# Moving the all-masked-row fallback term out of the head of each PSUM accumulation, with the DVE, Pool and PE hand-offs around it

A Trainium2 kernel in raw Bass, reviewed for correctness before it was run.

## The reference

~~~python
import numpy as np
import jax
import jax.numpy as jnp
def _softmax(x, axis=-1):
    return jax.nn.softmax(x, axis=axis)
def _gelu(x):
    return jax.nn.gelu(x, approximate=True)
def _silu(x):
    return jax.nn.silu(x)
def _sigmoid(x):
    return jax.nn.sigmoid(x)
def _layernorm(x, axis=-1, eps=1e-05):
    m = jnp.mean(x, axis=axis, keepdims=True)
    v = jnp.var(x, axis=axis, keepdims=True)
    return (x - m) / jnp.sqrt(v + eps)
def _scatter_add(tgt, idx, src, axis=0):
    return tgt.at[idx].add(src)
def _segment_sum(src, seg, n):
    return jax.ops.segment_sum(src, seg, n)
kernel_name = 'mk_adj_preln_d1_adj_r2_2b2e38'
def setup_inputs(seed: int=0):
    np.random.seed(seed)
    _w = jnp.asarray
    def _rec_inputs():
        import jax
        import jax.numpy as jnp
        _gk = jax.random.key(seed)
        x = -0.0002928 + 1 * jax.random.normal(jax.random.fold_in(_gk, 1), (4096, 256), jnp.float32)
        _a = jax.random.bernoulli(jax.random.fold_in(_gk, 2), 0.00390625, (4096, 4096))
        adj = _a.astype(jnp.int32)
        return (x, adj)
    x, adj = _rec_inputs()
    def _L0_gnn_setup():
        import jax, jax.numpy as jnp
        import numpy as np
        N = 4096
        IN_F = 256
        OUT_F = 256
        ALPHA = 0.2
        key = jax.random.key(seed)
        k1, k2, k3, k4, k5 = jax.random.split(key, 5)
        inp = jax.random.normal(k1, (N, IN_F), dtype=jnp.float32)
        adj = jax.random.randint(k2, (N, N), 0, 2, dtype=jnp.int32)
        W1 = jax.random.normal(k3, (IN_F, OUT_F), dtype=jnp.float32) * (1.0 / np.sqrt(IN_F))
        b1 = jnp.zeros((OUT_F,), dtype=jnp.float32)
        a = jax.random.normal(k4, (2 * OUT_F,), dtype=jnp.float32) * (1.0 / np.sqrt(2 * OUT_F))
        a1 = a[:OUT_F]
        a2 = a[OUT_F:]
        b2 = jnp.zeros((), dtype=jnp.float32)
        return {'inp': inp, 'adj': adj, 'W1': W1, 'b1': b1, 'a1': a1, 'a2': a2, 'b2': b2}
    _L0_gnn_all = _L0_gnn_setup()
    _L0_gnn_in = {k: v for k, v in _L0_gnn_all.items() if k in ('W1', 'b1', 'a1', 'a2', 'b2')}
    del _L0_gnn_all
    return {'x': x, 'adj': adj, 'L0_gnn_W1': _L0_gnn_in['W1'], 'L0_gnn_b1': _L0_gnn_in['b1'], 'L0_gnn_a1': _L0_gnn_in['a1'], 'L0_gnn_a2': _L0_gnn_in['a2'], 'L0_gnn_b2': _L0_gnn_in['b2']}
def reference(x, adj, L0_gnn_W1, L0_gnn_b1, L0_gnn_a1, L0_gnn_a2, L0_gnn_b2):
    import jax
    import jax.numpy as jnp
    def _L0_gnn_ref(inp, adj, W1, b1, a1, a2, b2):
        import jax, jax.numpy as jnp
        import numpy as np
        N = 4096
        IN_F = 256
        OUT_F = 256
        ALPHA = 0.2
        h = inp @ W1 + b1
        e = jax.nn.leaky_relu((h @ a1)[:, None] + (h @ a2)[None, :] + b2, ALPHA)
        attention = jnp.where(adj > 0, e, jnp.float32(-1000000000000.0))
        attention = jax.nn.softmax(attention, axis=1)
        h_prime = attention @ h
        return jax.nn.elu(h_prime)
    h = jnp.maximum(_layernorm(x, axis=-1), 0.0)
    x = x + _L0_gnn_ref(h, adj, L0_gnn_W1, L0_gnn_b1, L0_gnn_a1, L0_gnn_a2, L0_gnn_b2)
    return x
_drawn_inputs = setup_inputs
def setup_inputs(seed=0):
    import zlib
    import numpy as np
    out = dict(_drawn_inputs(seed))
    spreads = {'L0_gnn_b1': (0.0, 0.1)}
    factors = {}
    for name, (base, spread) in spreads.items():
        noise = np.random.default_rng([zlib.crc32(name.encode()), seed]).standard_normal(out[name].shape)
        drawn = base * np.exp(spread * noise) if base else spread * noise
        out[name] = jnp.asarray(drawn.astype(out[name].dtype))
    for name, factor in factors.items():
        out[name] = (out[name] * factor).astype(out[name].dtype)
    return out
~~~

## The kernel before

This version passed the check below.

~~~python
from contextlib import ExitStack
import concourse.bass as bass
from concourse import mybir
P = 128
N = 4096
F = 256
KC = F // P
TILES = N // P
BANKS = 8
CW = BANKS * P
CHUNKS = N // CW
PAIRS = TILES // 2
SLOTS = 4
ROUNDS = PAIRS // SLOTS
GT = 4
GROUPS = TILES // GT
NORM_ACT = 2
HW = F + 2
EPS = 1e-5
SLOPE = 0.2
TOP = 70.0
HALF = 4
TINY = 2.0 ** -100
EARLY = 6 * GT
FIRST_ROUND, LAST_ROUND = 0, ROUNDS - 1
def pair_no(ic, r, c):
    return ic * PAIRS + r * SLOTS + c
def source(r, c):
    return r * (2 * SLOTS) + 2 * c
def ahead(ic, r, c, k):
    if c + k < SLOTS:
        return ic, r, c + k
    if r is LAST_ROUND:
        return ic + 1, 0, c + k - SLOTS
    return ic, r + 1, c + k - SLOTS
def at_least(n, least):
    return not isinstance(n, int) or n >= least
def build(nc, adj_t, x, W1, vectors, out):
    fp32, fp32r, i32 = mybir.dt.float32, mybir.dt.float32r, mybir.dt.int32
    ALU, ACT, AX = mybir.AluOpType, mybir.ActivationFunctionType, mybir.AxisListType
    ds = bass.ds
    x_v = x.rearrange("(t p) f -> p t f", p=P)
    out_v = out.rearrange("(t p) f -> p t f", p=P)
    ctx = ExitStack()
    with ctx:
        def sb(name, shape, dt=fp32):
            return ctx.enter_context(nc.sbuf_tensor(name, shape, dt))
        def over(name, shape, dt, host, skip=0):
            return nc.alloc_sbuf_tensor_at(name, shape, dt, offset=nc.lookup_mloc(host).addr + skip)
        def sem(name):
            return ctx.enter_context(nc.semaphore(name))
        hp_hi = sb("hp_hi", [P, TILES, HW], fp32r)
        hp_lo = sb("hp_lo", [P, TILES, HW], fp32r)
        h_raw = over("h_raw", [P, TILES, HW], fp32, hp_lo)
        R = sb("R", [P, N])
        adj_s = sb("adj_s", [P, SLOTS, 2, CW], i32)
        adj_w = adj_s[:, :, :, :].bitcast(fp32)
        w_hi = sb("w_hi", [P, SLOTS, 2, CW], fp32r)
        w_lo = sb("w_lo", [P, SLOTS, 2, CW], fp32r)
        y = sb("y", [P, BANKS, HW])
        e_s = sb("e_s", [P, HALF, F])
        o_s = sb("o_s", [P, BANKS, F])
        x_s = over("x_s", [P, TILES, F], fp32, w_lo)
        xn = over("xn", [P, 2, GT, F], fp32, w_hi, 2 * 2 * CW * 4)
        hnT = over("hnT", [P, 2, KC, GT * P], fp32r, w_hi, 3 * 2 * CW * 4)
        hnT_lo = over("hnT_lo", [P, 2, KC, GT * P], fp32r, w_hi, 2 * CW * 4)
        junk = over("junk", [P, 6, F], fp32, y)
        s1rep = over("s1rep", [P, 2, GT, P], fp32, e_s)
        hsrep = over("hsrep", [P, KC, P], fp32, o_s)
        vec = over("vec", [P, 3 * F + 1], fp32, o_s, KC * P * 4)
        W_lo = over("W_lo", [P, KC, HW], fp32r, o_s, KC * P * 4 + (3 * F + 8) * 4)
        W1x = over("W1x", [P, KC, HW], fp32, y, 6 * F * 4)
        x_end = adj_w[:, 0, :, :].rearrange("p s (b f) -> p (s b) f", f=F)
        e_end = y
        W_hi = sb("W_hi", [P, KC, HW], fp32r)
        b1x = sb("b1x", [P, HW])
        w1a1 = sb("w1a1", [P, KC])
        ident = sb("ident", [P, P])
        ones = sb("ones", [P, P])
        stats = sb("stats", [P, GROUPS, GT, 6])
        mom = sb("mom", [P, GROUPS, 4, GT])
        mean = sb("mean", [P, TILES])
        var = sb("var", [P, TILES])
        std = sb("std", [P, TILES])
        rstd = sb("rstd", [P, TILES])
        shift = sb("shift", [P, TILES])
        eps = sb("eps", [P, 1])
        ba = sb("ba", [P, 2])
        hs = sb("hs", [P, KC, GROUPS])
        hsum = sb("hsum", [P, KC])
        h_sum = sb("h_sum", [P, HW])
        h_tiny = sb("h_tiny", [P, HW], fp32r)
        ones64 = sb("ones64", [P, P], fp32r)
        gm = sb("gm", [P, 8])
        p = sb("p", [P, TILES])
        u = sb("u", [P, TILES])
        s2 = sb("s2", [P, TILES])
        cr = sb("cr", [P, TILES])
        cp = sb("cp", [P, TILES])
        rden = sb("rden", [P, BANKS])
        ps = ctx.enter_context(nc.psum_tensor("ps", [P, BANKS, 512], fp32))
        H0, S0 = 2, 6
        x_in = [sem(f"x_in{g}") for g in range(GROUPS)]
        w_in = sem("w_in")
        vec_in = sem("vec_in")
        adj_in = [sem(f"adj_in{s}") for s in range(SLOTS)]
        pool_c = sem("pool_c")
        pool_l = sem("pool_l")
        stat_ready = sem("stat_ready")
        rstd_ready = sem("rstd_ready")
        w1x_ready = sem("w1x_ready")
        g3_ready = sem("g3_ready")
        dve_c = sem("dve_c")
        const_ready = sem("const_ready")
        s1_ready = sem("s1_ready")
        var_ready = sem("var_ready")
        std_ready = sem("std_ready")
        xn_act = sem("xn_act")
        xn_ready = sem("xn_ready")
        tp_ready = sem("tp_ready")
        hn_ready = sem("hn_ready")
        hn_lo_ready = sem("hn_lo_ready")
        h_ready = sem("h_ready")
        h_kept = sem("h_kept")
        s_ready = sem("s_ready")
        s_kept = sem("s_kept")
        hsrep_ready = sem("hsrep_ready")
        hsum_ps = sem("hsum_ps")
        pmax_ready = sem("pmax_ready")
        pmaxT_ready = sem("pmaxT_ready")
        g1_ready = sem("g1_ready")
        g_ps = sem("g_ps")
        g_ready = sem("g_ready")
        c_ready = sem("c_ready")
        p_ready = sem("p_ready")
        u_ready = sem("u_ready")
        R_ready = sem("R_ready")
        ones_col = sem("ones_col")
        tiny_ready = sem("tiny_ready")
        prep_done = sem("prep_done")
        eps_ready = sem("eps_ready")
        hp_tile = sem("hp_tile")
        dve_y = sem("dve_y")
        dve_o = sem("dve_o")
        hp_first = sem("hp_first")
        hp_whole = sem("hp_whole")
        hp_pair = sem("hp_pair")
        hp_ready = sem("hp_ready")
        signed = sem("signed")
        masked = sem("masked")
        hi_ready = sem("hi_ready")
        lo_ready = sem("lo_ready")
        pe_done = sem("pe_done")
        bank_done = sem("bank_done")
        evacuated = sem("evacuated")
        y_ready = sem("y_ready")
        e_ready = sem("e_ready")
        xo_in = sem("xo_in")
        x_end_in = sem("x_end_in")
        summed = sem("summed")
        rd_end = sem("rd_end")
        e_end_ready = sem("e_end_ready")
        em_end = sem("em_end")
        elu_end = sem("elu_end")
        o_end = sem("o_end")
        o_last = sem("o_last")
        stored = sem("stored")
        stored_end = sem("stored_end")
        block = ctx.enter_context(nc.Block())
        @block.sync
        def _(sp):
            def load_nodes(g):
                sp.dma_start(x_s[:, g * GT:(g + 1) * GT, :], x_v[:, g * GT:(g + 1) * GT, :]).then_inc(x_in[g], 16)
            def load_adj(n, s):
                sp.dma_start(adj_s[:, s, :, :], adj_t[ds(n, 1), :, :, :].rearrange("a p s c -> p (a s) c"))\
                    .then_inc(adj_in[s], 16)
            def load_x(ic):
                sp.dma_start(o_s[:, :, :], x_v[:, ds(ic * BANKS, BANKS), :]).then_inc(xo_in, 16)
            def store(ic, hf):
                sp.wait_ge(summed, ic * 2 + hf + 2)
                sp.dma_start(out_v[:, ds(ic * BANKS + hf * HALF, HALF), :], o_s[:, hf * HALF:(hf + 1) * HALF, :])\
                    .then_inc(stored, 16)
            for g in range(GROUPS):
                load_nodes(g)
                if g == 3:
                    load_adj(0, 0)
            for s in range(1, SLOTS):
                load_adj(s, s)
            def chunk(ic, first=False, last=False):
                for r in range(ROUNDS):
                    for s in range(SLOTS):
                        n = pair_no(ic, r, s)
                        if not (last and r == LAST_ROUND):
                            sp.wait_ge(lo_ready, n + 1)
                            load_adj(n + SLOTS, s)
                        if not first and r in (2, 3) and s == 0:
                            store(ic - 1, r - 2)
                        if not last and (r, s) == (3, 3):
                            if not first:
                                sp.wait_ge(stored, ic * 32)
                            load_x(ic)
                        if last and (r, s) == (3, 0):
                            sp.wait_ge(lo_ready, n + 1)
                            sp.dma_start(x_end, x_v[:, (CHUNKS - 1) * BANKS:CHUNKS * BANKS, :]).then_inc(x_end_in, 16)
            chunk(0, first=True)
            with sp.Fori(1, CHUNKS - 1) as ic:
                chunk(ic)
            chunk(CHUNKS - 1, last=True)
            for ib in range(BANKS):
                if ib < BANKS - 1:
                    sp.wait_ge(o_end, ib + 1)
                else:
                    sp.wait_ge(o_last, 1)
                sp.dma_start(out_v[:, (CHUNKS - 1) * BANKS + ib, :], x_end[:, ib, :]).then_inc(stored_end, 16)
            sp.wait_ge(stored, (CHUNKS - 1) * 32)
            sp.wait_ge(stored_end, BANKS * 16)
        @block.gpsimd
        def _(pool):
            pool.memset(ones[:, :], 1.0).then_inc(pool_c, 1)
            pool.memset(ident[:, :], 0.0).then_inc(pool_c, 1)
            pool.wait_ge(pool_c, 2)
            pool.affine_select(out=ident[:, :], in_=ident[:, :], compare_op=ALU.not_equal, fill=1.0, base=0,
                               pattern=[[-1, P]], channel_multiplier=1).then_inc(pool_c, 1)
            links = [0]
            def link(ins):
                links[0] += 1
                ins.then_inc(pool_l, 1)
                pool.wait_ge(pool_l, links[0])
            def moments(g):
                pool.wait_ge(stat_ready, g + 1)
                st, mo = stats[:, g, :, :], mom[:, g, :, :]
                pool.tensor_tensor(mo[:, 0, :], st[:, :, 1], st[:, :, 4], ALU.add)
                pool.tensor_tensor(mo[:, 1, :], st[:, :, 1], st[:, :, 4], ALU.subtract)
                link(pool.tensor_tensor(mo[:, 2, :], st[:, :, 2], st[:, :, 5], ALU.add))
                pool.tensor_scalar(mean[:, g * GT:(g + 1) * GT], mo[:, 0, :], 0.5, None, ALU.mult)
                pool.tensor_tensor(mo[:, 3, :], mo[:, 1, :], mo[:, 1, :], ALU.mult)
                link(pool.tensor_scalar(mo[:, 2, :], mo[:, 2, :], 4.0 / F, None, ALU.mult))
                pool.tensor_tensor(var[:, g * GT:(g + 1) * GT], mo[:, 3, :], mo[:, 2, :], ALU.add).then_inc(var_ready, 1)
            def exponents(g):
                tiles = slice(g * GT, (g + 1) * GT)
                pool.wait_ge(h_kept, 2 * (g + 1))
                pool.tensor_scalar(cr[:, tiles], h_raw[:, tiles, F + 1], gm[:, 3:4], TOP, ALU.add, ALU.min)
                pool.tensor_copy(s2[:, tiles], h_raw[:, tiles, F])
                pool.tensor_scalar(cp[:, tiles], h_raw[:, tiles, F], -(1 - SLOPE), TOP, ALU.mult, ALU.min).then_inc(c_ready, 1)
            for g in range(4):
                moments(g)
            pool.wait_ge(g3_ready, 1)
            for g in range(GROUPS):
                if g + 4 < GROUPS:
                    moments(g + 4)
                exponents(g)
            pool.wait_ge(x_end_in, 16)
            for ib in range(BANKS - 1):
                o = x_end[:, ib, :]
                pool.wait_ge(elu_end, ib + 1)
                pool.tensor_tensor(o, e_end[:, ib, 0:F], o, ALU.add).then_inc(o_end, 1)
        @block.scalar
        def _(act):
            act.dma_start(W1x[:, :, 0:F], W1.rearrange("(c p) f -> p c f", p=P)).then_inc(w_in, 16)
            act.dma_start(vec[:, :], vectors.partition_broadcast(P)).then_inc(vec_in, 16)
            def root(g):
                act.wait_ge(var_ready, g + 1)
                act.activation(std[:, g * GT:(g + 1) * GT], var[:, g * GT:(g + 1) * GT], ACT.Sqrt,
                               scale=0.25, bias=eps[:, 0:1]).then_inc(std_ready, 1)
            def normalise(g):
                act.wait_ge(rstd_ready, g + 1)
                if g >= 2:
                    act.wait_ge(tp_ready, KC * (g - 1))
                for t in range(NORM_ACT):
                    tile = g * GT + t
                    last = act.activation(xn[:, g % 2, t, :], x_s[:, tile, :], ACT.Identity,
                                          scale=rstd[:, tile:tile + 1], bias=shift[:, tile:tile + 1])
                last.then_inc(xn_act, 1)
            def relu_T(g):
                if g >= 2:
                    act.wait_ge(h_ready, 2 * (g - 1))
                for kc in range(KC):
                    act.wait_ge(tp_ready, KC * g + kc + 1)
                    act.activation(hnT[:, g % 2, kc, :], ps[:, kc, :], ACT.Relu,
                                   accum_out=hs[:, kc, g:g + 1]).then_inc(hn_ready, 1)
            def repeat_s1(g):
                if g >= 2:
                    act.wait_ge(s_ready, g - 1)
                act.wait_ge(c_ready, g + 1)
                act.activation(s1rep[:, g % 2, :, :],
                               cr[:, g * GT:(g + 1) * GT].unsqueeze(2).broadcast_to([P, GT, P]),
                               ACT.Copy).then_inc(s1_ready, 1)
            def keep_s(g):
                act.wait_ge(s_ready, g + 1)
                act.activation(R[:, g * GT * P:(g + 1) * GT * P], ps[:, S0 + g % 2, :], ACT.Copy).then_inc(s_kept, 1)
            def exp_R(ic):
                part = R[:, ds(ic * CW, CW)]
                act.activation(part, part, ACT.Exp).then_inc(R_ready, 1)
            def sign(ic, r, c):
                act.wait_ge(adj_in[c], (ic * ROUNDS + r + 1) * 16)
                act.activation(adj_w[:, c, :, :], adj_s[:, c, :, :], ACT.Sign).then_inc(signed, 1)
            def high(ic, r, c):
                n = pair_no(ic, r, c)
                act.wait_ge(masked, n + 1)
                if at_least(n, SLOTS):
                    act.wait_ge(pe_done, n - SLOTS + 1)
                act.activation(w_hi[:, c, :, :], adj_w[:, c, :, :], ACT.Relu).then_inc(hi_ready, 1)
            act.preload_act_table(ACT.Sqrt)
            act.wait_ge(eps_ready, 1)
            root(0)
            normalise(0)
            root(1)
            normalise(1)
            relu_T(0)
            sign(0, 0, 0)
            for g in range(GROUPS):
                if g + 1 < GROUPS:
                    relu_T(g + 1)
                if g == 0:
                    root(2)
                if g + 2 < GROUPS:
                    normalise(g + 2)
                if g + 3 < GROUPS:
                    root(g + 3)
                if g >= 1:
                    repeat_s1(g - 1)
                if g == 6:
                    act.wait_ge(c_ready, EARLY // GT)
                    act.activation(p[:, 0:EARLY], cp[:, 0:EARLY], ACT.Exp).then_inc(p_ready, 1)
                    act.wait_ge(s_kept, CW // (GT * P))
                    exp_R(0)
                if g >= 2:
                    keep_s(g - 2)
                if g == 7:
                    high(0, 0, 0)
                if g == 2:
                    sign(0, 0, 1)
            repeat_s1(GROUPS - 1)
            act.activation(p[:, EARLY:TILES], cp[:, EARLY:TILES], ACT.Exp).then_inc(p_ready, 1)
            act.wait_ge(g_ready, 1)
            act.activation(u[:, :], s2[:, :], ACT.Exp, bias=gm[:, 4:5]).then_inc(u_ready, 1)
            def hp_begin():
                for jb in range(2):
                    act.activation(hp_hi[:, jb, :], h_raw[:, jb, :], ACT.Copy, scale=u[:, jb:jb + 1]).then_inc(hp_tile, 1)
            def scale_h(r, c):
                for s in range(2):
                    rows = h_raw[:, ds(source(r, c) + s, 1), :]
                    last = act.activation(rows, rows, ACT.Copy, scale=u[:, ds(source(r, c) + s, 1)])
                last.then_inc(hp_whole, 1)
            def round_h(r, c):
                pair = ds(source(r, c), 2)
                act.wait_ge(hp_whole, pair_no(0, r, c))
                act.activation(hp_hi[:, pair, :], h_raw[:, pair, :], ACT.Copy).then_inc(hp_pair, 1)
            def evacuate(ic):
                act.wait_ge(summed, 2 * ic + 1)
                for ib in range(BANKS):
                    if ib < BANKS - 1:
                        act.wait_ge(bank_done, ic * (BANKS - 1) + ib + 1)
                    else:
                        act.wait_ge(pe_done, ic * PAIRS + PAIRS)
                    act.activation(y[:, ib, :], ps[:, ib, 0:HW], ACT.Copy).then_inc(evacuated, 1)
            def exp_y(ic, hf, js):
                for j in js:
                    ib = hf * HALF + j
                    act.activation(e_s[:, j, :].unsqueeze(1), y[:, ds(ib, 1), 0:F], ACT.Exp,
                                   scale=rden[:, ds(ib, 1)]).then_inc(e_ready, 1)
            def round_of(ic, r, first, last):
                inner = r is not FIRST_ROUND and r is not LAST_ROUND
                for c in range(SLOTS):
                    if first and not (r is LAST_ROUND and c == SLOTS - 1):
                        round_h(*ahead(ic, r, c, 1)[1:])
                    if first and not (r is LAST_ROUND and c >= SLOTS - 2):
                        scale_h(*ahead(ic, r, c, 2)[1:])
                    if inner and c == 1 and not first:
                        act.wait_ge(y_ready, ic)
                        act.wait_ge(summed, (ic - 1) * 2 + r)
                    if not (first and r is FIRST_ROUND and c == 0):
                        high(ic, r, c)
                    if r is FIRST_ROUND and c == 0 and not first:
                        evacuate(ic - 1)
                    if not (last and r is LAST_ROUND and c >= SLOTS - 2):
                        sign(*ahead(ic, r, c, 2))
                    if r is FIRST_ROUND and c == 2 and not last:
                        exp_R(ic + 1)
                    if inner and not first and c in (1, 2):
                        exp_y(ic - 1, r - 1, (2 * c - 2, 2 * c - 1))
            def chunk(ic, first=False, last=False):
                round_of(ic, FIRST_ROUND, first, last)
                with act.Fori(1, ROUNDS - 1) as r:
                    round_of(ic, r, first, last)
                round_of(ic, LAST_ROUND, first, last)
            act.wait_ge(ones_col, 1)
            act.wait_ge(u_ready, 1)
            hp_begin()
            scale_h(0, 1)
            keep_s(GROUPS - 2)
            keep_s(GROUPS - 1)
            act.wait_ge(s_kept, GROUPS)
            chunk(0, first=True)
            with act.Fori(1, CHUNKS - 1) as ic:
                chunk(ic)
            chunk(CHUNKS - 1, last=True)
            for ib in range(BANKS):
                act.wait_ge(rd_end, ib + 1)
                act.activation(e_end[:, ib, 0:F], ps[:, ib, 0:F], ACT.Exp, scale=rden[:, ib:ib + 1]).then_inc(e_end_ready, 1)
        @block.tensor
        def _(pe):
            def transposes(g, u):
                pe.wait_ge(xn_ready, g + 1)
                pe.wait_ge(xn_act, g + 1)
                for kc in range(KC):
                    if at_least(g, 1):
                        pe.wait_ge(hn_lo_ready, (g - 1) * KC + kc + 1)
                    for t in range(GT):
                        last = pe.transpose(ps[:, kc, t * P:(t + 1) * P], xn[:, u, t, kc * P:(kc + 1) * P],
                                            ident[:, :])
                    last.then_inc(tp_ready, 1)
            def project(g, u):
                pe.wait_ge(hn_lo_ready, g * KC + KC)
                for t in range(GT):
                    if at_least(g, 1) and t % (GT // 2) == 0:
                        pe.wait_ge(h_kept, 2 * g - 1 + t // (GT // 2))
                    acc, node = ps[:, H0 + t, 0:HW], slice(t * P, (t + 1) * P)
                    for kc in range(KC):
                        pe.matmul(acc, hnT[:, u, kc, node], W_hi[:, kc, :], start=kc == 0, stop=False)
                        pe.matmul(acc, hnT[:, u, kc, node], W_lo[:, kc, :], start=False, stop=False)
                        last = pe.matmul(acc, hnT_lo[:, u, kc, node], W_hi[:, kc, :], start=False, stop=kc == KC - 1)
                    if t % (GT // 2) == GT // 2 - 1:
                        last.then_inc(h_ready, 1)
            def spread(g, u):
                pe.wait_ge(s1_ready, g + 1)
                if at_least(g, 2):
                    pe.wait_ge(s_kept, g - 1)
                for t in range(GT):
                    last = pe.transpose(ps[:, S0 + u, t * P:(t + 1) * P], s1rep[:, u, t, :], ident[:, :])
                last.then_inc(s_ready, 1)
            pe.wait_ge(pool_c, 3)
            transposes(0, 0)
            pe.wait_ge(const_ready, 1)
            transposes(1, 1)
            project(0, 0)
            transposes(2, 0)
            project(1, 1)
            spread(0, 0)
            transposes(3, 1)
            project(2, 0)
            spread(1, 1)
            with pe.Fori(2, GROUPS // 2) as k:
                transposes(2 * k, 0)
                project(2 * k - 1, 1)
                spread(2 * k - 2, 0)
                transposes(2 * k + 1, 1)
                project(2 * k, 0)
                spread(2 * k - 1, 1)
            project(GROUPS - 1, 1)
            pe.wait_ge(hsrep_ready, 1)
            for kc in range(KC):
                last = pe.matmul(ps[:, 0, 0:F], hsrep[:, kc, :], W1x[:, kc, 0:F], start=kc == 0, stop=kc == KC - 1)
            last.then_inc(hsum_ps, 1)
            spread(GROUPS - 2, 0)
            pe.wait_ge(pmax_ready, 1)
            pe.transpose(ps[0:1, 1, 0:P], gm[:, 0:1], ident[:, :]).then_inc(pmaxT_ready, 1)
            pe.wait_ge(g1_ready, 1)
            pe.matmul(ps[:, H0, 0:1], ones[0:1, 0:P], gm[0:1, 1:2], start=True, stop=True).then_inc(g_ps, 1)
            spread(GROUPS - 1, 1)
            def start_sum(ib):
                pe.matmul(ps[:, ib, 0:HW], ones64[:, :], h_tiny[:, :], start=True, stop=False)
            def pair(ic, m, b, first, begin=False):
                n = ic * PAIRS + m
                for part, w in ((0, w_hi), (1, w_lo)):
                    pe.wait_ge((hi_ready, lo_ready)[part], n + 1)
                    for s in range(2):
                        if first and part == 0:
                            if begin:
                                pe.wait_ge(hp_first, s + 1)
                            else:
                                pe.wait_ge(hp_ready, m)
                        hh = hp_hi[:, ds(2 * m + s, 1), :]
                        hl = hp_lo[:, ds(2 * m + s, 1), :]
                        for ib in range(BANKS):
                            acc = ps[:, ib, 0:HW].unsqueeze(1)
                            block_w = w[:, b, s, ib * P:(ib + 1) * P]
                            if begin and part == 0 and s == 0 and not (first and ib < S0):
                                if first:
                                    pe.wait_ge(s_kept, GROUPS + ib - S0 - 1)
                                else:
                                    pe.wait_ge(evacuated, (ic - 1) * BANKS + ib + 1)
                                start_sum(ib)
                            last = pe.matmul(acc, block_w, hh, start=False, stop=False)
                            if part == 0:
                                pe.matmul(acc, block_w, hl, start=False, stop=False)
                last.then_inc(pe_done, 1)
            def last_pairs(ic, m, b, first, n):
                pe.wait_ge(lo_ready, ic * PAIRS + m + n)
                if first:
                    pe.wait_ge(hp_ready, m + n - 1)
                for ib in range(BANKS):
                    acc = ps[:, ib, 0:HW].unsqueeze(1)
                    col = slice(ib * P, (ib + 1) * P)
                    for k in range(n):
                        for s in range(2):
                            hh = hp_hi[:, ds(2 * (m + k) + s, 1), :]
                            hl = hp_lo[:, ds(2 * (m + k) + s, 1), :]
                            end = k == n - 1 and s == 1
                            pe.matmul(acc, w_hi[:, b + k, s, col], hh, start=False, stop=False)
                            pe.matmul(acc, w_hi[:, b + k, s, col], hl, start=False, stop=False)
                            last = pe.matmul(acc, w_lo[:, b + k, s, col], hh, start=False, stop=end)
                    if ib < BANKS - 1:
                        last.then_inc(bank_done, 1)
                last.then_inc(pe_done, n)
            def chunk(ic, first=False, tail=1):
                for b in range(SLOTS):
                    pair(ic, b, b, first, begin=b == 0)
                with pe.Fori(1, ROUNDS - 1) as r:
                    for b in range(SLOTS):
                        pair(ic, r * SLOTS + b, b, first)
                for b in range(SLOTS - tail):
                    pair(ic, PAIRS - SLOTS + b, b, first)
                last_pairs(ic, PAIRS - tail, SLOTS - tail, first, tail)
            pe.wait_ge(prep_done, 1)
            for ib in range(S0):
                start_sum(ib)
            chunk(0, first=True)
            with pe.Fori(1, CHUNKS - 1) as ic:
                chunk(ic)
            chunk(CHUNKS - 1, tail=2)
        @block.vector
        def _(dve):
            links = [0]
            def link(ins):
                links[0] += 1
                ins.then_inc(dve_c, 1)
                dve.wait_ge(dve_c, links[0])
            dve.sem_inc(summed, 1)
            dve.memset(eps[:, :], EPS).then_inc(eps_ready, 1)
            def statistics(g):
                dve.wait_ge(x_in[g], 16)
                for t in range(GT):
                    last = dve.bn_stats(stats[:, g, t, :], x_s[:, g * GT + t, :])
                last.then_inc(stat_ready, 1)
            def invert(g):
                tiles = slice(g * GT, (g + 1) * GT)
                dve.wait_ge(std_ready, g + 1)
                link(dve.reciprocal(rstd[:, tiles], std[:, tiles]))
                dve.scalar_tensor_tensor(shift[:, tiles], mean[:, tiles], -1.0, rstd[:, tiles], ALU.mult, ALU.mult)\
                    .then_inc(rstd_ready, 1)
            def normalise(g):
                if g >= 2:
                    dve.wait_ge(tp_ready, KC * (g - 1))
                for t in range(NORM_ACT, GT):
                    tile = g * GT + t
                    last = dve.tensor_scalar(xn[:, g % 2, t, :], x_s[:, tile, :], mean[:, tile:tile + 1],
                                             rstd[:, tile:tile + 1], ALU.subtract, ALU.mult)
                last.then_inc(xn_ready, 1)
            def low_T(g):
                if g >= 2:
                    dve.wait_ge(h_ready, 2 * (g - 1))
                for kc in range(KC):
                    dve.wait_ge(hn_ready, KC * g + kc + 1)
                    dve.scalar_tensor_tensor(hnT_lo[:, g % 2, kc, :], ps[:, kc, :], 0.0,
                                             hnT[:, g % 2, kc, :].bitcast(fp32), ALU.max, ALU.subtract)\
                        .then_inc(hn_lo_ready, 1)
            def keep_h(g):
                for hf in range(2):
                    dve.wait_ge(h_ready, 2 * g + hf + 1)
                    t0 = hf * GT // 2
                    dve.tensor_tensor(h_raw[:, g * GT + t0:g * GT + t0 + GT // 2, :], ps[:, H0 + t0:H0 + t0 + GT // 2, 0:HW],
                                      b1x[:, :].unsqueeze(1).broadcast_to([P, GT // 2, HW]), ALU.add).then_inc(h_kept, 1)
            def weights():
                dve.wait_ge(w_in, 16)
                dve.wait_ge(vec_in, 16)
                dve.tensor_copy(b1x[:, 0:F], vec[:, 2 * F:3 * F])
                dve.memset(b1x[:, F:HW], 0.0)
                for kc in range(KC):
                    for a, dst in ((0, w1a1[:, kc:kc + 1]), (1, W1x[:, kc, F:F + 1])):
                        last = dve.tensor_tensor_reduce(out=junk[:, 2 * kc + a, :], in0=W1x[:, kc, 0:F], in1=vec[:, a * F:(a + 1) * F],
                                                        scale=1.0, scalar=0.0, op0=ALU.mult, op1=ALU.add, accum_out=dst)
                link(last)
                for kc in range(KC):
                    last = dve.tensor_scalar(W1x[:, kc, F + 1:HW], w1a1[:, kc:kc + 1], 1 - SLOPE, None, ALU.mult)
                last.then_inc(w1x_ready, 1)
            def split_weights():
                dve.wait_ge(w1x_ready, 1)
                link(dve.tensor_copy(W_hi[:, :, :], W1x[:, :, :]))
                dve.tensor_tensor(W_lo[:, :, :], W1x[:, :, :], W_hi[:, :, :].bitcast(fp32), ALU.subtract).then_inc(const_ready, 1)
            def scalars():
                for a in range(2):
                    last = dve.tensor_tensor_reduce(out=junk[:, 4 + a, :], in0=vec[:, 2 * F:3 * F], in1=vec[:, a * F:(a + 1) * F], scale=1.0,
                                                    scalar=0.0, op0=ALU.mult, op1=ALU.add, accum_out=ba[:, a:a + 1])
                link(last)
                link(dve.tensor_tensor(gm[:, 6:7], ba[:, 0:1], ba[:, 1:2], ALU.add))
                dve.tensor_scalar(gm[:, 3:4], gm[:, 6:7], vec[:, 3 * F:3 * F + 1], 1 - SLOPE, ALU.add, ALU.mult).then_inc(g3_ready, 1)
            def mask(ic, r, c):
                n = pair_no(ic, r, c)
                dve.wait_ge(signed, n + 1)
                for s in range(2):
                    sgn = adj_w[:, c, s, :]
                    last = dve.scalar_tensor_tensor(sgn, R[:, ds(ic * CW, CW)], p[:, ds(source(r, c) + s, 1)], sgn,
                                                    ALU.max, ALU.mult)
                last.then_inc(masked, 1)
            def low(ic, r, c):
                n = pair_no(ic, r, c)
                dve.wait_ge(hi_ready, n + 1)
                if at_least(n, SLOTS):
                    dve.wait_ge(pe_done, n - SLOTS + 1)
                dve.scalar_tensor_tensor(w_lo[:, c, :, :], adj_w[:, c, :, :], 0.0, w_hi[:, c, :, :].bitcast(fp32),
                                         ALU.max, ALU.subtract).then_inc(lo_ready, 1)
            statistics(0)
            statistics(1)
            invert(0)
            normalise(0)
            weights()
            invert(1)
            normalise(1)
            split_weights()
            low_T(0)
            statistics(2)
            scalars()
            statistics(3)
            for g in range(GROUPS):
                if 0 < g < GROUPS - 2:
                    invert(g + 2)
                if g + 1 < GROUPS:
                    low_T(g + 1)
                if g == 0:
                    invert(2)
                if g + 2 < GROUPS:
                    normalise(g + 2)
                if g + 4 < GROUPS:
                    statistics(g + 4)
                if g == 4:
                    dve.wait_ge(pool_c, 3)
                    dve.memset(h_sum[:, F:F + 1], float(N))
                    link(dve.memset(h_sum[:, F + 1:HW], 0.0))
                    dve.tensor_scalar(ones64[:, :], ones[:, :], 1.0 / 64, None, ALU.mult)
                if g == 7:
                    dve.wait_ge(hn_ready, GROUPS * KC)
                    link(dve.reduce_sum(hsum[:, :], hs[:, :, :], AX.X))
                    for kc in range(KC):
                        last = dve.tensor_scalar(hsrep[:, kc, :], ones[:, :], hsum[:, kc:kc + 1], None, ALU.mult)
                    last.then_inc(hsrep_ready, 1)
                    dve.wait_ge(p_ready, 1)
                    dve.wait_ge(R_ready, 1)
                    mask(0, 0, 0)
                keep_h(g)
            dve.wait_ge(h_kept, 2 * GROUPS)
            dve.reduce_max(gm[:, 0:1], h_raw[:, :, F], AX.X).then_inc(pmax_ready, 1)
            dve.wait_ge(pmaxT_ready, 1)
            dve.reduce_max(gm[0:1, 1:2], ps[0:1, 1, 0:P], AX.X).then_inc(g1_ready, 1)
            dve.wait_ge(c_ready, GROUPS)
            dve.wait_ge(pmax_ready, 1)
            dve.memset(h_raw[:, :, F], 1.0)
            dve.memset(h_raw[:, :, F + 1], 0.0).then_inc(ones_col, 1)
            dve.wait_ge(hsum_ps, 1)
            link(dve.scalar_tensor_tensor(h_sum[:, 0:F], b1x[:, 0:F], float(N), ps[:, 0, 0:F], ALU.mult, ALU.add))
            dve.wait_ge(g_ps, 1)
            dve.tensor_scalar(gm[:, 4:5], ps[:, H0, 0:1], -1.0, None, ALU.mult).then_inc(g_ready, 1)
            dve.tensor_scalar(h_tiny[:, :], h_sum[:, :], TINY, None, ALU.mult).then_inc(tiny_ready, 1)
            rest = slice(P // 2, P)
            dve.wait_ge(tiny_ready, 1)
            dve.scalar_tensor_tensor(h_tiny[rest, :], h_sum[rest, :], TINY, h_tiny[rest, :].bitcast(fp32),
                                     ALU.mult, ALU.subtract).then_inc(prep_done, 1)
            def invert_y(ic):
                dve.wait_ge(evacuated, ic * BANKS + BANKS)
                dve.reciprocal(rden[:, :], y[:, :, F]).then_inc(y_ready, 1)
            def output(ic, hf):
                k = ic * 2 + hf
                dve.wait_ge(e_ready, (k + 1) * HALF)
                dve.tensor_scalar(e_s[:, :, :], e_s[:, :, :], 1.0, -1.0, ALU.min, ALU.add).then_inc(dve_y, 1)
                dve.wait_ge(dve_y, k + 1)
                for j in range(HALF):
                    ib = hf * HALF + j
                    last = dve.scalar_tensor_tensor(e_s[:, j, :].unsqueeze(1), y[:, ds(ib, 1), 0:F], rden[:, ds(ib, 1)],
                                                    e_s[:, j, :].unsqueeze(1), ALU.mult, ALU.max)
                last.then_inc(dve_o, 1)
                dve.wait_ge(xo_in, ic * 16 + 16)
                dve.wait_ge(dve_o, k + 1)
                o = o_s[:, ds(hf * HALF, HALF), :]
                dve.tensor_tensor(o, e_s[:, :, :], o, ALU.add).then_inc(summed, 1)
            def low_h(r, c):
                pair = ds(source(r, c), 2)
                dve.wait_ge(hp_pair, pair_no(0, r, c))
                dve.tensor_tensor(hp_lo[:, pair, :], h_raw[:, pair, :], hp_hi[:, pair, :].bitcast(fp32), ALU.subtract)\
                    .then_inc(hp_ready, 1)
            def round_of(ic, r, first, last):
                inner = r is not FIRST_ROUND and r is not LAST_ROUND
                for c in range(SLOTS):
                    end = last and r is LAST_ROUND
                    if not (end and c == SLOTS - 1):
                        mask(*ahead(ic, r, c, 1))
                    low(ic, r, c)
                    if first and not (r is LAST_ROUND and c == SLOTS - 1):
                        low_h(*ahead(ic, r, c, 1)[1:])
                    if r is FIRST_ROUND and c == 3 and not first:
                        invert_y(ic - 1)
                    if inner and c == 3 and not first:
                        output(ic - 1, r - 1)
                    if r is LAST_ROUND and c == 0 and not last:
                        dve.wait_ge(R_ready, ic + 2)
            def chunk(ic, first=False, last=False):
                round_of(ic, FIRST_ROUND, first, last)
                with dve.Fori(1, ROUNDS - 1) as r:
                    round_of(ic, r, first, last)
                round_of(ic, LAST_ROUND, first, last)
            for jb in range(2):
                dve.wait_ge(hp_tile, jb + 1)
                dve.scalar_tensor_tensor(hp_lo[:, jb, :], h_raw[:, jb, :], u[:, jb:jb + 1], hp_hi[:, jb, :].bitcast(fp32),
                                         ALU.mult, ALU.subtract).then_inc(hp_first, 1)
            dve.wait_ge(p_ready, 2)
            chunk(0, first=True)
            with dve.Fori(1, CHUNKS - 1) as ic:
                chunk(ic)
            chunk(CHUNKS - 1, last=True)
            def begin_end(ib):
                if ib < BANKS - 1:
                    dve.wait_ge(bank_done, (CHUNKS - 1) * (BANKS - 1) + ib + 1)
                else:
                    dve.wait_ge(pe_done, CHUNKS * PAIRS)
                dve.reciprocal(rden[:, ib:ib + 1], ps[:, ib, F:F + 1]).then_inc(rd_end, 1)
            dve.wait_ge(summed, 2 * CHUNKS - 1)
            dve.wait_ge(x_end_in, 16)
            begin_end(0)
            for ib in range(BANKS):
                if ib + 1 < BANKS:
                    begin_end(ib + 1)
                e = e_end[:, ib, 0:F]
                dve.wait_ge(e_end_ready, ib + 1)
                dve.tensor_scalar(e, e, 1.0, -1.0, ALU.min, ALU.add).then_inc(em_end, 1)
                dve.wait_ge(em_end, ib + 1)
                dve.scalar_tensor_tensor(e, ps[:, ib, 0:F], rden[:, ib:ib + 1], e, ALU.mult, ALU.max).then_inc(elu_end, 1)
                if ib == BANKS - 1:
                    o = x_end[:, ib, :]
                    dve.wait_ge(elu_end, BANKS)
                    dve.tensor_tensor(o, e, o, ALU.add).then_inc(o_last, 1)
def kernel(x, adj, L0_gnn_W1, L0_gnn_b1, L0_gnn_a1, L0_gnn_a2, L0_gnn_b2):
    import numpy as np
    import concourse.bacc as bacc
    from concourse.bass_utils import run_bass_kernel_spmd
    tiles = np.asarray(adj).reshape(CHUNKS, CW, PAIRS, 2, P).transpose(0, 2, 4, 3, 1)
    arrays = {
        "adj_t": np.ascontiguousarray(tiles.reshape(CHUNKS * PAIRS, P, 2, CW)),
        "x": np.ascontiguousarray(x),
        "W1": np.ascontiguousarray(L0_gnn_W1),
        "vectors": np.concatenate([np.ravel(a) for a in (L0_gnn_a1, L0_gnn_a2, L0_gnn_b1, L0_gnn_b2)]),
    }
    nc = bacc.Bacc("TRN2", target_bir_lowering=False, num_devices=1)
    args = [nc.dram_tensor(name, a.shape, mybir.dt.from_np(a.dtype), kind="ExternalInput").ap()
            for name, a in arrays.items()]
    out = nc.dram_tensor("out", (N, F), mybir.dt.float32, kind="ExternalOutput").ap()
    build(nc, *args, out)
    r = run_bass_kernel_spmd(nc, [arrays], core_ids=[0])
    return r.results[0]["out"]
~~~

## The change

Each output row gets a tiny multiple of the column sums of h, so that a row with no neighbours comes out as the plain mean. The earlier version put this term in by a PE matmul that opened every bank's accumulation, so the PE had to wait for the term before its first chunk. The new version lets the first real matmul open each bank. For the first three chunks Pool adds the term to the evacuated `y`; for the last chunk, which is read straight from PSUM, the PE adds it just before the last pairs. The scaling and splitting of the term move into DVE's first round, off the critical path.

~~~diff
--- before.py
+++ after.py
@@ -152,8 +152,10 @@
         lo_ready = sem("lo_ready")
         pe_done = sem("pe_done")
         bank_done = sem("bank_done")
         evacuated = sem("evacuated")
+        hsum_kept = sem("hsum_kept")
+        y_whole = sem("y_whole")
         y_ready = sem("y_ready")
         e_ready = sem("e_ready")
         xo_in = sem("xo_in")
         x_end_in = sem("x_end_in")
@@ -248,8 +250,15 @@
             for g in range(GROUPS):
                 if g + 4 < GROUPS:
                     moments(g + 4)
                 exponents(g)
+            def add_tiny(ic):
+                pool.wait_ge(evacuated, ic * BANKS + BANKS)
+                pool.tensor_tensor(y[:, :, :], y[:, :, :], h_sum[:, :].unsqueeze(1).broadcast_to([P, BANKS, HW]),
+                                   ALU.add).then_inc(y_whole, 1)
+            pool.wait_ge(prep_done, 1)
+            for ic in range(CHUNKS - 1):
+                add_tiny(ic)
             pool.wait_ge(x_end_in, 16)
             for ib in range(BANKS - 1):
                 o = x_end[:, ib, :]
                 pool.wait_ge(elu_end, ib + 1)
@@ -457,10 +466,10 @@
             pe.transpose(ps[0:1, 1, 0:P], gm[:, 0:1], ident[:, :]).then_inc(pmaxT_ready, 1)
             pe.wait_ge(g1_ready, 1)
             pe.matmul(ps[:, H0, 0:1], ones[0:1, 0:P], gm[0:1, 1:2], start=True, stop=True).then_inc(g_ps, 1)
             spread(GROUPS - 1, 1)
-            def start_sum(ib):
-                pe.matmul(ps[:, ib, 0:HW], ones64[:, :], h_tiny[:, :], start=True, stop=False)
+            def add_tiny(ib):
+                pe.matmul(ps[:, ib, 0:HW], ones64[:, :], h_tiny[:, :], start=False, stop=False)
             def pair(ic, m, b, first, begin=False):
                 n = ic * PAIRS + m
                 for part, w in ((0, w_hi), (1, w_lo)):
                     pe.wait_ge((hi_ready, lo_ready)[part], n + 1)
@@ -474,25 +483,28 @@
                         hl = hp_lo[:, ds(2 * m + s, 1), :]
                         for ib in range(BANKS):
                             acc = ps[:, ib, 0:HW].unsqueeze(1)
                             block_w = w[:, b, s, ib * P:(ib + 1) * P]
-                            if begin and part == 0 and s == 0 and not (first and ib < S0):
-                                if first:
-                                    pe.wait_ge(s_kept, GROUPS + ib - S0 - 1)
-                                else:
-                                    pe.wait_ge(evacuated, (ic - 1) * BANKS + ib + 1)
-                                start_sum(ib)
-                            last = pe.matmul(acc, block_w, hh, start=False, stop=False)
+                            fresh = begin and part == 0 and s == 0
+                            if fresh and first and ib >= S0:
+                                pe.wait_ge(s_kept, GROUPS + ib - S0 - 1)
+                            if fresh and not first:
+                                pe.wait_ge(evacuated, (ic - 1) * BANKS + ib + 1)
+                            last = pe.matmul(acc, block_w, hh, start=fresh, stop=False)
                             if part == 0:
                                 pe.matmul(acc, block_w, hl, start=False, stop=False)
                 last.then_inc(pe_done, 1)
-            def last_pairs(ic, m, b, first, n):
+            def last_pairs(ic, m, b, first, n, last_chunk=False):
                 pe.wait_ge(lo_ready, ic * PAIRS + m + n)
+                if last_chunk:
+                    pe.wait_ge(prep_done, 1)
                 if first:
                     pe.wait_ge(hp_ready, m + n - 1)
                 for ib in range(BANKS):
                     acc = ps[:, ib, 0:HW].unsqueeze(1)
                     col = slice(ib * P, (ib + 1) * P)
+                    if last_chunk:
+                        add_tiny(ib)
                     for k in range(n):
                         for s in range(2):
                             hh = hp_hi[:, ds(2 * (m + k) + s, 1), :]
                             hl = hp_lo[:, ds(2 * (m + k) + s, 1), :]
@@ -502,24 +514,22 @@
                             last = pe.matmul(acc, w_lo[:, b + k, s, col], hh, start=False, stop=end)
                     if ib < BANKS - 1:
                         last.then_inc(bank_done, 1)
                 last.then_inc(pe_done, n)
-            def chunk(ic, first=False, tail=1):
+            def chunk(ic, first=False, last=False, tail=1):
                 for b in range(SLOTS):
                     pair(ic, b, b, first, begin=b == 0)
                 with pe.Fori(1, ROUNDS - 1) as r:
                     for b in range(SLOTS):
                         pair(ic, r * SLOTS + b, b, first)
                 for b in range(SLOTS - tail):
                     pair(ic, PAIRS - SLOTS + b, b, first)
-                last_pairs(ic, PAIRS - tail, SLOTS - tail, first, tail)
-            pe.wait_ge(prep_done, 1)
-            for ib in range(S0):
-                start_sum(ib)
+                last_pairs(ic, PAIRS - tail, SLOTS - tail, first, tail, last)
+            pe.wait_ge(hsum_kept, 1)
             chunk(0, first=True)
             with pe.Fori(1, CHUNKS - 1) as ic:
                 chunk(ic)
-            chunk(CHUNKS - 1, tail=2)
+            chunk(CHUNKS - 1, last=True, tail=2)
         @block.vector
         def _(dve):
             links = [0]
             def link(ins):
@@ -646,18 +656,21 @@
             dve.wait_ge(pmax_ready, 1)
             dve.memset(h_raw[:, :, F], 1.0)
             dve.memset(h_raw[:, :, F + 1], 0.0).then_inc(ones_col, 1)
             dve.wait_ge(hsum_ps, 1)
-            link(dve.scalar_tensor_tensor(h_sum[:, 0:F], b1x[:, 0:F], float(N), ps[:, 0, 0:F], ALU.mult, ALU.add))
+            dve.scalar_tensor_tensor(h_sum[:, 0:F], b1x[:, 0:F], float(N), ps[:, 0, 0:F], ALU.mult, ALU.add).then_inc(hsum_kept, 1)
             dve.wait_ge(g_ps, 1)
             dve.tensor_scalar(gm[:, 4:5], ps[:, H0, 0:1], -1.0, None, ALU.mult).then_inc(g_ready, 1)
-            dve.tensor_scalar(h_tiny[:, :], h_sum[:, :], TINY, None, ALU.mult).then_inc(tiny_ready, 1)
-            rest = slice(P // 2, P)
-            dve.wait_ge(tiny_ready, 1)
-            dve.scalar_tensor_tensor(h_tiny[rest, :], h_sum[rest, :], TINY, h_tiny[rest, :].bitcast(fp32),
-                                     ALU.mult, ALU.subtract).then_inc(prep_done, 1)
+            def tiny():
+                dve.wait_ge(hsum_kept, 1)
+                dve.tensor_scalar(h_sum[:, :], h_sum[:, :], TINY, None, ALU.mult).then_inc(tiny_ready, 1)
+                rest = slice(P // 2, P)
+                dve.wait_ge(tiny_ready, 1)
+                dve.tensor_copy(h_tiny[:, :], h_sum[:, :]).then_inc(tiny_ready, 1)
+                dve.wait_ge(tiny_ready, 2)
+                dve.tensor_tensor(h_tiny[rest, :], h_sum[rest, :], h_tiny[rest, :].bitcast(fp32), ALU.subtract).then_inc(prep_done, 1)
             def invert_y(ic):
-                dve.wait_ge(evacuated, ic * BANKS + BANKS)
+                dve.wait_ge(y_whole, ic + 1)
                 dve.reciprocal(rden[:, :], y[:, :, F]).then_inc(y_ready, 1)
             def output(ic, hf):
                 k = ic * 2 + hf
                 dve.wait_ge(e_ready, (k + 1) * HALF)
@@ -685,8 +698,10 @@
                         mask(*ahead(ic, r, c, 1))
                     low(ic, r, c)
                     if first and not (r is LAST_ROUND and c == SLOTS - 1):
                         low_h(*ahead(ic, r, c, 1)[1:])
+                    if first and r is FIRST_ROUND and c == 2:
+                        tiny()
                     if r is FIRST_ROUND and c == 3 and not first:
                         invert_y(ic - 1)
                     if inner and c == 3 and not first:
                         output(ic - 1, r - 1)
~~~

## The check

The check is the build for the chip, then a run in the instruction-level simulator with its race detector on. The run must end, and the outputs must be finite and agree with the reference within bounds. The ways it can end:

A. it passes
B. a data race: two accesses to the same memory (SBUF, PSUM or DRAM) that nothing orders, a PSUM bank conflict among them
C. a semaphore race: a wait that different increments can meet, or an increment or clear that is not ordered with a wait and can change what the wait sees
D. deadlock or hang: instructions wait on each other for ever, whether the build finds the cycle, the simulator stops, or the run times out
E. NaN or inf turns up in an output or on the way
F. wrong values: finite, but they differ from the reference by more than the check allows
G. a read of memory that was never written or still holds another tile's data, or an access out of bounds
H. the build refuses the kernel: no space, an operand or instruction that the hardware rules do not allow, or a check of the builder such as low-precision accumulation
I. the chip stops the program with an error

## The review, before the run

Constants: CHUNKS = 4, PAIRS = 16, BANKS = 8, ROUNDS = SLOTS = 4, HW = 258.

**PSUM banks at the start of chunk 0 (least trusted).** The PE used to wait for `prep_done`, which followed every DVE read of the preparation banks. It now waits only for `hsum_kept`, set by the DVE read of bank 0.
- Bank 2 is still read afterwards, by `dve.tensor_scalar(gm[:, 4:5], ps[:, H0, 0:1], ...)`. That read raises `g_ready`. ACT waits for it, writes `u`, then runs `hp_begin` and raises `hp_tile`. DVE waits for `hp_tile` and raises `hp_first`. The PE executes `pe.wait_ge(hp_first, s + 1)` before the bank loop, so its write to bank 2 is ordered.
- Bank 1 is read before `g1_ready`, on which the PE has waited.
- Banks 3 to 5 were last read by `keep_h(7)`, earlier in DVE order and closed by its wait for `h_kept` at 16.
- Banks 6 and 7 wait for `s_kept` at 7 and 8, as `GROUPS + ib - S0 - 1` gives.

**Accumulation flags.** `fresh` is true only for b = 0, part 0, s = 0, so each bank gets exactly one `start=True` per chunk. That matmul covers all 128 partitions and columns 0:258. The `hl` matmul and all later ones accumulate. From chunk 1, the wait for `evacuated` at `(ic - 1) * BANKS + ib + 1` precedes the opening matmul. In the last chunk, the PE `add_tiny` has `start=False` inside an open group and is issued before that bank's `bank_done` or the final `pe_done`.

**`h_sum` and `h_tiny`.**
- The bank-0 result goes to `h_sum` and raises `hsum_kept`, on which `tiny()` waits.
- The in-place scale raises `tiny_ready` to 1, the copy to 2, and the subtraction raises `prep_done`. Each step waits for the one before.
- The memsets of columns F and F+1 come much earlier, and the link on the second is waited for.
- `tiny()` runs once, because `first and r is FIRST_ROUND and c == 2` holds at one place.
- Pool reads `h_sum`, and the PE reads `h_tiny` and `ones64`, only after `prep_done`. Nobody writes them afterwards.

**`y`.**
- ACT writes all 258 columns of eight banks. Pool waits for `evacuated` at 8, 16 and 24, adds in place, and raises `y_whole` to 1, 2 and 3.
- `invert_y(ic - 1)` waits for `y_whole` at ic, and its `y_ready` gates ACT's `exp_y`. DVE's `output` follows in DVE order.
- The next `evacuate(ic)` waits for `summed` at 2·ic + 1, reached only after both outputs of the preceding chunk, hence after Pool's write.
- The final use as `e_end` follows `summed` at 7 and then `rd_end`.
- The overlays `junk` and `W1x` are dead by the first evacuation.

**Deadlock.** Pool has finished every `exponents` call before it blocks on `prep_done`, so it withholds nothing. DVE waits for `y_whole` after `low(ic, 0, 3)`. The evacuation needs only the previous chunk's PE work, whose `lo_ready` counts are already complete, and an earlier `summed`. No cycle. Pool reaches `x_end_in` after chunk 3's first-round evacuation, and SP's load does not depend on Pool's tail.

**Build rules.** Pool touches only SBUF, as the Trainium skill's PSUM page requires. The broadcast of `h_sum` has the form already used for `b1x`. The fp32-to-fp32r copy matches `W_hi`, and the subtraction matches `low_h`. Both inputs on `rest` start at partition 64. Two more semaphores make roughly eighty of the 256 on the core, of which some are reserved, and no buffer is added.

**Numerics.** An isolated row has y = 0, then h_sum·2⁻¹⁰⁰ over 4096·2⁻¹⁰⁰ = 2⁻⁸⁸. Its reciprocal, 2⁸⁸, is finite, and the reciprocal is taken only after the addition. In the last chunk, `ones64` gives 64·(1/64) of the high part plus the same of the low part. For ordinary rows the term is lost in rounding, as before.

Every suspicion is closed by a wait in the code. What remains is a detector or builder rule not visible here.

A 91%, B 3%, C 1%, D 1%, E 1%, F 1%, G 1%, H 1%, I 0%.

Forecast: A.

## The result

The version passed the check. It also gave the right result on a Trainium2 chip.

## Which parts matter

Each of these was run through the same check:

- the change without its part at lines 650 to 689 (from `link(dve.scalar_tensor_tensor(h_sum[:, 0:F], b1x[:, 0:F], float(N), ps`) of the kernel before: deadlocked ("DeadlockException: Deadlock detected! / simulate(): machine quiescent with 9 timeline(s) still parked — deadlock: /   core 0 I-1628: parked on SemWait { wait: SyncWait { sync_type: semaphore, id: 163, ant_name: Some("hsum_kept"), wait_mode: sem_ge_imm, wait_value: Some(1), wait_reg: None }, receive_overhead_ns: 12 }")

## Why

The version passed the check and was right on a chip. The one run with a part left out tests only the `hsum_kept` hand-off. The rest of this account is read from the code.

**The hand-off that was run.** The PE now stands at `pe.wait_ge(hsum_kept, 1)`, after `spread(GROUPS - 1, 1)` and before `chunk(0, first=True)`. The only increment is on DVE's bank-0 read, `dve.scalar_tensor_tensor(h_sum[:, 0:F], ...).then_inc(hsum_kept, 1)`. Without the DVE part, that instruction goes back to `link(...)`, and nothing raises `hsum_kept`. The PE waits before its first attention matmul for an increment that is nowhere in the code, and the run stopped with nine timelines parked. In the full version DVE reaches the increment after `hsum_ps`, which the PE raised earlier.

**Opening the banks earlier.** The old wait for `prep_done` covered the preparation reads of banks 0 to 5; banks 6 and 7 already waited for `s_kept`. Now each bank has its own cover.
- Bank 0 has `hsum_kept`, and bank 1 has `g1_ready`.
- Bank 2 is read once more, for `gm[:, 4:5]`. A chain runs from there through `g_ready`, `u`, `hp_tile` and `hp_first` to `pe.wait_ge(hp_first, s + 1)`, which stands before the loop over banks.
- Banks 3 to 5 were last read by `keep_h`, and DVE waits for `h_kept` at 16 before it goes on to raise `hsum_kept`.
- Banks 6 and 7 wait for `s_kept` at 7 and 8.

Had the `hp_first` wait stood after the bank loop, bank 2 could have been overwritten while still being read (not run).

**Exactly one opening.** `start=fresh` is true for one matmul per bank and chunk. The Trainium skill's PSUM page says such a matmul clears the written-bits of the whole bank over the quadrants it writes. A second `start=True` in a group, for instance on the new PE `add_tiny`, would therefore have thrown away the partial sum (not run). `add_tiny` uses `start=False` and is issued before the bank's `bank_done` or the final `pe_done`, so DVE's read of that bank sees it.

**Three engines on `y`.** ACT fills eight banks. Pool waits for `evacuated` at 8, 16 and 24 and adds in place, raising `y_whole` to 1, 2 and 3. DVE's `invert_y` waits for `y_whole` at the matching count. ACT's `exp_y` waits for `y_ready`, which follows. ACT's next overwrite waits for `summed` at 2·ic + 1, which needs both outputs of the chunk before. Had `invert_y` kept its wait on `evacuated`, DVE's read and Pool's write of `y` would have had no order. The part left out contained that line too, but the deadlock came first, so this was not shown.

**One order inside `tiny()`.** The scale, the copy and the subtraction are separated by waits on `tiny_ready` at 1 and 2, and `prep_done` comes last. Pool waits for it before its first add, so it cannot add the unscaled sums.

**What is not settled.** With an edge probability of 1/256, a row of 4096 has no neighbour with probability of about e⁻¹⁶. Over 4096 rows, about one drawn input in two thousand would hold such a row. For any other row the term, near 2⁻¹⁰⁰ times a column sum, is normally lost in rounding. So the pass shows that the term does no harm on the inputs that were run. It very probably says nothing about its value on an empty row, which rests on the arithmetic: 4096·2⁻¹⁰⁰ = 2⁻⁸⁸ has a finite reciprocal, and the quotient is the mean.

## On a chip

The check counts a PSUM bank conflict as a data race and reported none, but nothing shown says that it models every such conflict; the Trainium skill's PSUM page says the chip does not arbitrate two engines on one bank and quadrant at once, raises an error and may return wrong data. The chip run reported above gave the right result, but nothing shown says how many runs that covers.

## The review in hindsight

The review was right. The deciding step was to replace the removed `prep_done` wait bank by bank, above all for bank 2: "The PE executes `pe.wait_ge(hp_first, s + 1)` before the bank loop, so its write to bank 2 is ordered." The second was to follow `y` through Pool with the counts 8, 16, 24 against 1, 2, 3, and to check that the next evacuation waits for `summed`.

One real gap: the numerics paragraph works out an isolated row correctly but does not ask whether the drawn inputs contain one. At about 16 neighbours per row they almost surely do not. A value error confined to the fallback term could therefore pass the check. This did not affect the forecast.

## What to carry to other kernels

When a change replaces one broad wait by a narrower one, list every buffer and bank the broad wait protected and find for each the wait that now covers it, even if it runs through other engines. When an engine is put between a writer and a reader of a buffer, move the reader's wait to the new engine's signal, and check that the next overwrite comes after the new engine as well. A new semaphore needs its increment and its wait to arrive together: with the increment's part left out, this kernel deadlocked.
